# A change to a kernel

A Trainium2 kernel in raw Bass. Each change is traced through the code before it is run; then its result is given, and at the end why.

## The inputs

From the reference program:

~~~python
kernel_name = 'mk_early_fusion_d2_tok_img256_r4_ecc6dc'
~~~

The reference program's inputs, by name, type and shape:

~~~text
x: float32 [8, 1, 1024, 64]
txt: float32 [8, 32, 64]
L0_tok_d_gamma_batched: float32 [1024, 1024]
L0_tok_Wq: float32 [64, 64]
L0_tok_bq: float32 [64]
L0_tok_Wk: float32 [64, 64]
L0_tok_bk: float32 [64]
L0_tok_Wv: float32 [64, 64]
L0_tok_bv: float32 [64]
L0_tok_Wo: float32 [64, 64]
L0_tok_bo: float32 [64]
L0_tok_prelu_a: float32 []
L0_attn_qkv_w: float32 [64, 192]
L0_attn_qkv_b: float32 [192]
L0_attn_proj_w: float32 [64, 64]
L0_attn_proj_b: float32 [64]
L0_attn_rpb_table: float32 [127, 8]
L0_ffn_gate_w: float32 [64, 16]
L0_ffn_gate_b: float32 [16]
L0_ffn_w1: float32 [16, 64, 128]
L0_ffn_b1: float32 [16, 128]
L0_ffn_w2: float32 [16, 128, 64]
L0_ffn_b2: float32 [16, 64]
L0_ffn_gamma: float32 [64]
L0_ffn_beta: float32 [64]
L1_attn_Wq: float32 [64, 64]
L1_attn_Wkv: float32 [128, 64]
L1_attn_Wproj: float32 [64, 64]
L1_attn_bproj: float32 [64]
L1_ffn_ln1_w: float32 [64]
L1_ffn_ln2_w: float32 [64]
L1_ffn_wq: float32 [64, 64]
L1_ffn_wk: float32 [32, 64]
L1_ffn_wv: float32 [32, 64]
L1_ffn_wo: float32 [64, 64]
L1_ffn_router_w: float32 [8, 64]
L1_ffn_w1: float32 [8, 170, 64]
L1_ffn_w2: float32 [8, 64, 170]
L1_ffn_w3: float32 [8, 170, 64]
~~~

## The kernel

This version passes the check below. Parts that the changes do not touch are left out, as marked.

~~~python
from contextlib import ExitStack
import numpy as np
import concourse.bass as bass
from concourse import mybir
F32 = mybir.dt.float32
BF16 = mybir.dt.bfloat16
U32 = mybir.dt.uint32
ALU = mybir.AluOpType
ACT = mybir.ActivationFunctionType
AX = mybir.AxisListType
P = 128
B = 8
TX = 1024
TT = 32
N = TX + TT
C = 64
NT = 9
FULL = 8
NPAD = NT * P
BANK = 512
# ... lines 21 to 24 left out
class Names:
    def __init__(self, nc, ctx, const, stage):
        self.nc, self.ctx, self.const, self.stage = nc, ctx, const, stage
        self.side = ("left", "right")[const["building"] % 2]
    def sb(self, name, shape, dt=F32):
        return self.ctx.enter_context(self.nc.sbuf_tensor(f"{self.stage}_{name}", shape, dt, side=self.side))
    def sems(self, *names):
        held, made = self.const["held"][self.const["building"]]
        new = [held.enter_context(self.nc.semaphore(f"{self.stage}_{n}")) for n in names]
        made.extend(new)
        return new
    def pool_dma(self, const, n):
        return [const["ctx"].enter_context(self.nc.semaphore(f"{self.stage}_pool_dma{i}")) for i in range(n)]
# ... lines 38 to 92 left out
    parts = const["early"].get((no + 1, who), {})
    if slot in parts:
# ... lines 95 to 106 left out
def apart(eng, const):
    eng.sem_inc(const["passed"], 1)
def build_constants(pool, const):
    zeroed, made = const["zeroed"], const["made"]
    pool.memset(const["eye"][:, :], 0.0).then_inc(zeroed, 1)
    pool.memset(const["eye16"][:, :], 0.0).then_inc(zeroed, 1)
    pool.wait_ge(zeroed, 2)
# ... lines 114 to 116 left out
def at_least(eng, sem, value):
    if not isinstance(value, int) or value > 0:
        eng.wait_ge(sem, value)
def by_two(eng, step):
    step(0, 0, True, False)
    for it in range(0, (B - 2) // 2):
        for u in range(2):
            step(it * 2 + (1 + u), (1 + u) % 2, False, False)
    step(B - 1, (B - 1) % 2, False, True)
# ... lines 126 to 131 left out
def arrived(eng, sems, b, par, n=1):
    eng.wait_ge(sems[par], (b // 2 + 1) * 16 * n if isinstance(b, int) else (b - par) * 8 * n + 16 * n)
def token_mix(nc, a, const, ps, h_out):
    nt = FULL
# ... lines 136 to 138 left out
    place = {"activate": 1, "y_turn": 2, "x_turn": 3, "qk": 5, "v": 9, "rest": 7, "stack": 10}
    ACC, SIDE = (2, 3), (5, 6, 7)
    QK_BANK, V_BANK = (7, 5, 6, 7), 5
    with ExitStack() as ctx:
        nm = Names(nc, ctx, const, "mix")
        gam = nm.sb("gam", [P, nt, TX])
        gamT = nm.sb("gamT", [P, nt, TX])
# ... lines 146 to 154 left out
        x = nm.sb("x", [P, 2, nt, C])
        xrest = nm.sb("xrest", [P, nt, C])
        xs = nm.sb("xs", [P, nt, 4, C], BF16)
        x1 = nm.sb("x1", [P, TX], BF16)
        x2 = nm.sb("x2", [P, TX], BF16)
        hi2 = nm.sb("hi2", [P, 2, BANK], BF16)
        rest2 = nm.sb("rest2", [P, 4, BANK])
        mid2 = nm.sb("mid2", [P, 2, BANK], BF16)
        q1 = nm.sb("q1", [P, 2, TX], BF16)
        q2 = nm.sb("q2", [P, 2, TX], BF16)
        kA = nm.sb("kA", [P, 2, TX], BF16)
# ... lines 166 to 176 stand in the diff
                 "yt_mm", "res_made", "stored", "txt_out")
        S = dict(zip(names, nm.sems(*names)))
        x_in = nm.sems("x_in0", "x_in1")
        gam_in = nm.sems("gam_in0", "gam_in1")
        GT = (*range(0, NS, 2), *range(1, NS, 2))
        block = const["block"]
        h_img = h_out.rearrange("(b n) c -> b n c", n=N)
        def beside(b, par, first, last, n, end_parts, front_parts):
            for at, part in end_parts:
                if at == n and not first:
                    part(b - 1, 1 - par)
# ... lines 188 to 204 left out
        def _(sp):
            enter(sp, const, "sp")
            def load(b, par):
                sp.dma_start(x[:, par, :, :], a["x"][bass.ds(b, 1), 0].rearrange("b (t p) c -> p (b t) c", p=P))\
                    .then_inc(x_in[par], 16)
            load(0, 0)
            for i in range(nt):
                sp.dma_start(gam[:, i, :], a["L0_tok_d_gamma_batched"][i * P:(i + 1) * P, :]).then_inc(gam_in[i // 4], 16)
# ... lines 213 to 217 left out
            sp.wait_ge(S["rest_made"], 1)
            load(2, 0)
            sp.dma_start(h_img[:, TX:N, :], a["txt"]).then_inc(S["txt_out"], 16)
            for it in range(0, (B - 4) // 2):
                for u in range(2):
                    b = it * 2 + u
                    store(b)
                    sp.wait_ge(S["rest_made"], b + 2)
                    load(b + 3, (u + 1) % 2)
            sp.wait_ge(S["rest_made"], B - 2)
# ... lines 228 to 233 left out
        def _(pool):
            enter(pool, const, "pool")
            def front(b, par):
                pool.wait_ge(S["hi_made"], b + 1)
                pool.tensor_tensor(xrest[:, :, :], x[:, par, :, :], xs[:, :, 0, :], ALU.subtract).then_inc(S["rest_made"], 1)
                pool.wait_ge(S["mid_made"], b + 1)
                pool.tensor_tensor(xs[:, :, 2, :], xrest[:, :, :], xs[:, :, 1, :], ALU.subtract).then_inc(S["low_made"], 1)
# ... lines 241 to 306 left out
            def step(b, par, first, last):
                for n in range(NS):
                    scores(b, par, n + 2, last)
                    if n % 2:
                        weigh(b, par, n // 2)
                    beside(b, par, first, last, n, end_parts, front_parts)
# ... lines 313 to 344 left out
        def _(act):
# ... lines 346 to 359 left out
            def front(b, par):
# ... lines 361 to 366 left out
                def mid(i):
                    act.wait_ge(S["qrest_made"], b * 4 + i + 1)
                    dst = mid2[:, i, :] if i < 2 else kB[:, par, (i % 2) * BANK:(i % 2 + 1) * BANK]
                    act.activation(dst, rest2[:, i, :], ACT.Identity).then_inc(S["qmid_made"], 1)
                for i in range(4):
                    act.wait_ge(S["qk_mm"], b * 4 + i + 1)
                    dst = hi2[:, i, :] if i < 2 else kA[:, par, (i % 2) * BANK:(i % 2 + 1) * BANK]
# ... lines 374 to 388 left out
            def step(b, par, first, last):
                if not first:
                    end(b - 1, 1 - par)
                    end_rows(b - 1, 1 - par)
                if not last:
                    front(b + 1, 1 - par)
                if b + 2 < B:
                    split(b + 2, par)
# ... lines 397 to 423 left out
        def _(dve):
            enter(dve, const, "dve")
            def rest(i):
                def part(b, par):
                    dve.wait_ge(S["qhi_made"], b * 4 + i + 1)
                    src = hi2[:, i, :] if i < 2 else kA[:, par, (i % 2) * BANK:(i % 2 + 1) * BANK]
# ... lines 430 to 447 left out
            def values(b, par):
                dve.wait_ge(S["v_mm"], b + 1)
                dve.tensor_tensor(v[:, par, :, :], ps[:, V_BANK, :].rearrange("p (t c) -> p t c", c=C),
                                  bv[:, :].unsqueeze(1).broadcast_to([P, nt, C]), ALU.add).then_inc(S["v_made"], 1)
            def activate(b, par):
                dve.wait_ge(S["y_cp"], b + 1)
                dve.tensor_scalar(neg[:, :], y[:, :], 0.0, slope[:, 0:1], ALU.min, ALU.mult).then_inc(S["neg_made"], 1)
                dve.wait_ge(S["neg_made"], b + 1)
                at_least(dve, S["yt_mm"], b)
                dve.scalar_tensor_tensor(yact[:, :], y[:, :], 0.0, neg[:, :], ALU.max, ALU.add).then_inc(S["y_act"], 1)
# ... lines 458 to 460 left out
            def step(b, par, first, last):
                for n in range(NS):
                    dve.wait_ge(S["s_mm"], b * NS + n + 1)
                    at_least(dve, S["pv_mm"], b * nt + n // 2 - 1)
                    dve.tensor_tensor(g[:, n % 4, :], ps[:, n % 2, :], gamT[:, n // 2, (n % 2) * BANK:(n % 2 + 1) * BANK],
                                      ALU.mult).then_inc(S["g_made"], 1)
                    beside(b, par, first, last, n, end_parts, front_parts)
# ... lines 468 to 470 left out
            dve.tensor_tensor(wr[:, :], wf[:, :], wA[:, :], ALU.subtract).then_inc(S["wr_made"], 1)
            dve.wait_ge(S["wb_made"], 1)
            dve.tensor_tensor(wC[C:P, :], wr[C:P, :], wB[C:P, :], ALU.subtract).then_inc(S["wc_made"], 1)
# ... lines 474 to 480 left out
            for i in range(4):
                rest(i)(0, 0)
# ... lines 483 to 492 left out
            by_two(dve, step)
# ... lines 494 to 497 left out
def ln_scale(dve, stats, var, rstd, sq, sems, k, n):
    var_made, root_made, rstd_made = sems
    dve.tensor_scalar(var[:, 0:n], stats[:, 0:n, 1], LN_EPS, None, ALU.add).then_inc(var_made, 1)
    dve.wait_ge(root_made, k + 1)
    dve.reciprocal(rstd[:, 0:n], sq[:, 0:n]).then_inc(rstd_made, 1)
def heads_prep(nc, a, const, ps, h_in, qt_d, kt_d, v_d, vt_d):
    H, D = 8, 8
    R = 64
    with ExitStack() as ctx:
        nm = Names(nc, ctx, const, "pre")
        h = nm.sb("h", [P, 2, NT, C])
        bst = nm.sb("bst", [P, NT, 6])
        stats = nm.sb("stats", [P, NT, 2])
# ... lines 511 to 524 stand in the diff
        t126r = nm.sb("t126r", [P, 2, H])
        (w_in, w_scaled, zeroed, ones_set, t_in, t_split, consts_set, st_made, agg_made, var_made, tail_set, half_set,
         rstd_made, xn_made, xt_mm, xt_cp, qkv_mm, hi_made, rest_made, qmid_made, kmid_made, low_made, qt_mm, qt_cp, kt_cp,
         tail_cp, vt_made, q_out, k_out, vt_out) = nm.sems(
            "w_in", "w_scaled", "zeroed", "ones_set", "t_in", "t_split", "consts_set", "st_made", "agg_made",
            "var_made", "tail_set", "half_set", "rstd_made", "xn_made", "xt_mm", "xt_cp", "qkv_mm", "hi_made", "rest_made",
# ... lines 531 to 536 stand in the diff
        def tiles(m):
            return 2 if m < NB - 1 else 1
        def parts(x, m, slot0, n, step=1):
            t = x[:, 2 * m:2 * m + tiles(m), :].rearrange("p t (h r) -> p (t h) r", r=R)
            t = t[:, :, (1 + slot0) * D:7 * D].rearrange("p a (s d) -> p a s d", d=D)
            return t[:, :, 0:(n - 1) * step + 1:step, :]
        arrived_rows = const["ready_of"][const["building"] - 1]
        def ready(sp, b):
            for x in (q_out, k_out, vt_out):
                sp.wait_ge(x, 16 * (b + 1))
            sp.wait_ge(v_out[b % 2], 16 * (b // 2 + 1))
        const["ready_of"][const["building"]] = ready
        def load(sp, b, par):
            arrived_rows(sp, b)
            src = h_b[bass.ds(b, 1), :, :]
            sp.dma_start(h[:, par, 0:FULL, :], src[:, 0:TX, :].rearrange("b (t p) c -> p (b t) c", p=P)).then_inc(h_in_s[par], 16)
            for r in (0, TT):
                sp.dma_start(h[r:r + TT, par, FULL, :], src[:, TX:N, :].rearrange("b n c -> (b n) c")).then_inc(h_in_s[par], 16)
        def measure(dve, b, par):
            arrived(dve, h_in_s, b, par, 3)
            for t in range(NT):
                st = dve.bn_stats(bst[:, t, :], h[:, par, t, :])
            st.then_inc(st_made, 1)
            dve.wait_ge(st_made, b + 1)
            apart(dve, const)
            for t in range(NT):
                st = dve.bn_aggr(stats[:, t, :], bst[:, t, :])
            st.then_inc(agg_made, 1)
            dve.wait_ge(agg_made, b + 1)
            dve.tensor_scalar(var[:, :], stats[:, :, 1], LN_EPS, None, ALU.add).then_inc(var_made, 1)
# ... lines 567 to 575 stand in the diff
            sp.dma_start(w[0:C, :], a["L0_attn_qkv_w"]).then_inc(w_in, 16)
            sp.dma_start(w[C:C + 1, :], a["L0_attn_qkv_b"].rearrange("(o c) -> o c", o=1)).then_inc(w_in, 16)
            sp.dma_start(t126[:, :], a["L0_attn_rpb_table"][126:127, :].broadcast_to([P, H])).then_inc(t_in, 16)
            load(sp, 1, 1)
        const["early"][const["building"], "dve"] = {1: lambda dve: measure(dve, 0, 0), 2: lambda dve: norm(dve, 0, 0)}
        yield fetch
        @block.sync
# ... lines 583 to 668 stand in the diff
                    if c >= 3:
                        if c % 2:
                            pe.wait_ge(qt_cp, b * 4 + (c - 3) // 2 + 1)
# ... lines 672 to 719 stand in the diff
                                        ps[s * TT:(s + 1) * TT, 3 + NB - 1, 2 * C:3 * C]
                                        .rearrange("p (h d) -> p h d", d=D)[:, s:H:2, :], ACT.Identity)
# ... lines 722 to 803 stand in the diff
    stage = "cau"
    U = 4
    PPB = kt_d.shape[1]
    pairs = B * PPB
    RM = 96
    MR = 8
    D = 16
    DV = D + 1
    RING, MRING, QT = 4, 3, 3
    groups = []
    for t in range(3):
# ... lines 815 to 821 left out
    group_of = [n for n, (_, g) in enumerate(groups) for _ in g]
    third_last = [max(n for n, (t, _) in enumerate(groups) if t == x) for x in range(3)]
    maxes = []
    for j in range(FULL):
        n = -(-(j + 1) * P // BANK)
# ... lines 827 to 830 left out
    side = ([("max", 1, m) for m in range(AHEAD, NM)] + [("max", 2, m) for m in range(BETWEEN)]
            + [("turn", 1, w) for w in range(QT)] + [("max", 2, m) for m in range(BETWEEN, AHEAD)])
    assert len(side) % MRING == 0
    cut = [len(side) * c // NU for c in range(NU + 1)]
    with ExitStack() as ctx:
        nm = Names(nc, ctx, const, stage)
        qT = nm.sb("qT", [P, U, 2, N], BF16)
        kT = nm.sb("kT", [P, U, N], BF16)
# ... lines 839 to 848 left out
        (set_up, mpart_set, ms_set, mask_set, s_mm, p_made, pv_mm, o_cp, mx_mm, mx_red, m_row, m_hi, m_r1, m_mid, c_made,
         t_mm, t_cp) = nm.sems(
# ... lines 851 to 853 left out
        loads = nm.sems("load0", "load1", "load2", "load3")
# ... lines 855 to 870 left out
        def load(sp, it, u):
            bi, pp = pair_of(it, u)
            if pp == 0:
                arrived_heads(sp, (it * U + u) // PPB)
            for dst, src in ((qT[:, u, :, :], qt_d[bi, pp].rearrange("b w p n -> p (b w) n")),
                             (kT[:, u, :], kt_d[bi, pp].rearrange("b p n -> (b p) n")),
                             (v[:, u, :, :, :], v_d[bi, pp].rearrange("b p (t s d) -> (b p) t s d", t=NT, s=2)),
                             (vt[:, u, :, :], vt_d[bi].rearrange("b p (h d) -> (b p) h d", d=32)[:, 2 * pp:2 * pp + 2, :])):
                sp.dma_start(dst, src).then_inc(loads[u], 16)
# ... lines 880 to 895 left out
        def _(pool):
# ... lines 897 to 905 left out
            def step(it):
                for u in range(U):
                    pool.wait_ge(o_cp, (it * U + u + 1) * 3)
                    for g in range(4):
                        s, par = g // 2, g % 2
                        bi, pp = pair_of(it, u)
                        r = (2 * pp + s) * DV
                        dst = o_d[bi, par, r:r + DV, :].rearrange("b p n -> (b p) n")
                        pool.dma_start(dst, o[32 * g:32 * g + DV, u % 2, :]).then_inc(stored[u % 2], 16)
# ... lines 915 to 917 left out
        def _(pe):
# ... lines 919 to 948 left out
            def turn(w, slot):
                bank = ps[:, 4 + slot, :].bitcast(BF16)
                if w == QT - 1:
                    mm = pe.transpose(bank[:, 0:2 * TT], ms[0:2 * TT, FULL, 0:P], eye[0:2 * TT, 0:2 * TT])
                else:
                    for t in range(FULL):
                        mm = pe.transpose(bank[:, t * P:(t + 1) * P], ms[:, t, w * P:(w + 1) * P], eye[:, :])
                mm.then_inc(t_mm, 1)
            def side_step(it, u, pos, last):
# ... lines 958 to 960 left out
                k, slot = it * U + u, (u + ahead) % U
# ... lines 962 to 1106 left out
            def step(it, last):
                for u in range(U - 1 if last else U):
                    make(it * U + u + 1, (u + 1) % U)
# ... lines 1110 to 1112 left out
def attend_heads(nc, a, const, ps, qt_d, kt_d, v_d, vt_d, o_d, corner):
# ... lines 1114 to 1117 left out
    D = 8
    DV = D + 1
# ... lines 1120 to 1134 left out
    cut = [len(side) * c // NU for c in range(NU + 1)]
    with ExitStack() as ctx:
        nm = Names(nc, ctx, const, stage)
        qT = nm.sb("qT", [P, U, N], BF16)
        mz = nm.sb("mz", [P, 2, NT, P], BF16)
        kT = nm.sb("kT", [P, U, N], BF16)
# ... lines 1141 to 1225 left out
        def _(pool):
# ... lines 1227 to 1231 left out
            def step(it):
                for u in range(U):
                    pool.wait_ge(o_cp, (it * U + u + 1) * 3)
                    for g in range(4):
                        s, par = g // 2, g % 2
                        r = (2 * u + s) * DV
                        dst = o_d[bass.ds(it, 1), par, r:r + DV, :].rearrange("b p n -> (b p) n")
                        pool.dma_start(dst, o[32 * g:32 * g + DV, u % 2, :]).then_inc(stored[u % 2], 16)
# ... lines 1240 to 1242 left out
        def _(pe):
# ... lines 1244 to 1276 left out
            def turn(w, u, pos):
# ... lines 1278 to 1285 left out
            def side_step(it, u, pos, last):
# ... lines 1287 to 1289 left out
                k, slot = it * U + u, (u + ahead) % U
# ... lines 1291 to 1442 left out
            def step(it, last):
                for u in range(U - 1 if last else U):
                    make(it * U + u + 1)
# ... lines 1446 to 1449 left out
def project(nc, a, const, ps, stage, heads, D, o_d, w_in_d, bias_d, res_d, h_out, least=None):
    NO = o_d.shape[1]
    DV = D + 1
    HR = heads * DV
    OB, RB = 3, 4
    with ExitStack() as ctx:
        nm = Names(nc, ctx, const, stage)
# ... lines 1457 to 1464 left out
        res = nm.sb("res", [P, RB, NT, C])
# ... lines 1466 to 1479 left out
        parts = ((0, C), (C, HR))
        arrived_heads = const["ready_of"][const["building"] - 1]
        def load(eng, b):
            arrived_heads(eng, b)
            at_least(eng, S["sum_made" if NO == 2 else "ot_mm"], b - OB + 1)
            for r0, r1 in parts:
                eng.dma_start(o[r0:r1, b % OB, :, :], o_d[bass.ds(b, 1), :, r0:r1, :].rearrange("b e r n -> r (b e) n"))\
                    .then_inc(o_in[b % OB], 16)
# ... lines 1488 to 1557 left out
        def _(pe):
            enter(pe, const, "pe")
            def front(b, par):
# ... lines 1561 to 1565 left out
                for t in range(NT):
                    src = osum[:, par, t * P:t * P + rows(t)] if NO == 2 else o[:, b % OB, 0, t * P:t * P + rows(t)]
# ... lines 1568 to 1570 left out
            def turn(b, par):
# ... lines 1572 to 1665 left out
def moe(nc, a, const, ps, stage, relu, E, h_in, outer, h_out, gate_w, gate_b, norm_w, w1_d, b1_d, w3_d, w2_d, b2_d,
# ... lines 1667 to 1683 left out
    with ExitStack() as ctx:
        nm = Names(nc, ctx, const, stage)
# ... lines 1686 to 1699 left out
        stats = nm.sb("stats", [P, MT, 2])
        var = nm.sb("var", [P, MT])
        half = nm.sb("half", [P, MT])
        rstd = nm.sb("rstd", [P, MT])
        cen = nm.sb("cen", [P, MT, C])
        xn = nm.sb("xn", [P, 2, MT, C])
# ... lines 1706 to 1734 left out
        res = nm.sb("res", [P, MT, C])
# ... lines 1736 to 1744 left out
        WB, SIDE, ACC = 4, 6, 7
# ... lines 1746 to 1772 left out
        def load(sp, k, par):
            arrived_rows(sp, ((k + 1) * MN - 1) // N)
            for s in range(2):
                sp.dma_start(tiles_of(h[:, par, :, :], s), rows_of(h_in, k, s)).then_inc(h_sem[par], 16)
# ... lines 1777 to 1801 left out
        def norm(dve, j, par):
# ... lines 1803 to 1806 left out
                dve.tensor_tensor(xn[:, par, :, :], cen[:, :, :], scale, ALU.mult).then_inc(S["xn_made"], 1)
            else:
                dve.tensor_tensor(cen[:, :, :], h[:, par, :, :], scale, ALU.mult).then_inc(S["cen_made"], 1)
# ... lines 1810 to 1875 left out
        def _(pool):
# ... lines 1877 to 1888 left out
            def root(j, par):
                pool.wait_ge(S["var_made"], j + 1)
                pool.tensor_tensor(rstd[:, :], var[:, :], half[:, :], ALU.pow).then_inc(S["rstd_made"], 1)
# ... lines 1892 to 1907 left out
            def step(k, par, first, last):
                for n in range(NH):
                    beside(k, par, first, last, n, end_parts, route_parts)
                    if last and n == 7:
                        early(pool, const, "pool", 1)
# ... lines 1913 to 2069 left out
        def _(dve):
            enter(dve, const, "dve")
            def top_(j, par):
                made(dve, j, "lg_mm")
                got = ps[:, SIDE, 0:MT * E].rearrange("p (t e) -> p t e", e=E)
# ... lines 2075 to 2174 left out
            def step(k, par, first, last):
                for n in range(NH):
                    m, r = hr(n), (par * NH + n) % RING
                    src, bank = act1, WB
                    dve.wait_ge(S["act_made"], k * NH + n + 1)
                    dve.wait_ge(S["wb_mm"], k * NH + n + 1)
                    if not relu:
# ... lines 2182 to 2185 left out
                        src, bank = sw, 2
# ... lines 2187 to 2214 left out
def expert_units(nc, a, const, ps, stage, h_in, outer, h_out, gate_w, norm_w, w1_d, w3_d, w2_d, sel_d):
    E, EP, E3 = 8, 4, 24
    UN = 3 * EP
# ... lines 2218 to 2234 left out
    with ExitStack() as ctx:
        nm = Names(nc, ctx, const, stage)
# ... lines 2237 to 2248 left out
        rstd = nm.sb("rstd", [P, MT])
        cen = nm.sb("cen", [P, MT, C])
        xn = nm.sb("xn", [P, 2, MT, C])
# ... lines 2252 to 2274 left out
        res = nm.sb("res", [P, MT, C])
# ... lines 2276 to 2288 left out
        def at(step, offset):
            j, rest = divmod(step - offset, UN)
# ... lines 2291 to 2304 left out
        def load(sp, j, par):
            arrived_rows(sp, (j * 2 * EN + 2 * en(j) - 1) // N)
            for s in range(2):
                sp.dma_start(tiles_of(h[:, par, :, :], j, s), rows_of(h_in, j, s)).then_inc(h_sem[par], 16)
        def stats(dve, j):
# ... lines 2310 to 2351 left out
        def _(pool):
# ... lines 2353 to 2360 left out
            def norm(j):
# ... lines 2362 to 2393 left out
        def _(pe):
# ... lines 2395 to 2429 left out
            def first(n):
# ... lines 2431 to 2602 left out
def linear_attn(nc, a, const, ps, h_in, o_d):
    H, D = 8, 8
    DV = D + 1
    with ExitStack() as ctx:
        nm = Names(nc, ctx, const, "lin")
        h = nm.sb("h", [P, 2, NT, C])
        bst = nm.sb("bst", [P, NT, 6])
        stats = nm.sb("stats", [P, NT, 2])
        var = nm.sb("var", [P, NT])
        half = nm.sb("half", [P, NT])
        rstd = nm.sb("rstd", [P, NT])
        xn = nm.sb("xn", [P, NT, C])
# ... lines 2615 to 2640 left out
        def load(sp, b, par):
            arrived_rows(sp, b)
            bi = bass.ds(b, 1)
            sp.dma_start(h[:, par, 0:FULL, :], h_b[bi, 0:TX, :].rearrange("b (t p) c -> p (b t) c", p=P)).then_inc(h_sem[par], 16)
            sp.dma_start(h[0:TT, par, FULL, :], h_b[bi, TX:N, :].rearrange("b n c -> (b n) c")).then_inc(h_sem[par], 16)
        def made(dve, k, name):
            dve.wait_ge(S[name], k + 1)
        def measure(dve, b, par):
# ... lines 2649 to 2659 left out
        def norm(dve, b, par):
            made(dve, b, "rstd_made")
            at_least(dve, S["xt_mm"], b * 3)
            for t in range(NT):
                dve.tensor_scalar(xn[:, t, :], h[:, par, t, :], stats[:, t, 0:1], rstd[:, t:t + 1], ALU.subtract,
                                  ALU.mult).then_inc(S["xn_made"], 1)
        def root(pool, b):
            pool.wait_ge(S["var_made"], b + 1)
            pool.tensor_tensor(rstd[:, :], var[:, :], half[:, :], ALU.pow).then_inc(S["rstd_made"], 1)
            pool.wait_ge(S["rstd_made"], b + 1)
# ... lines 2670 to 2690 left out
            def step(b, par, more):
                if more:
                    sp.wait_ge(S["xn_made"], (b + 1) * NT)
                    load(sp, b + 2, par)
# ... lines 2695 to 2711 left out
            def turn(b):
                for t in range(NT):
                    pe.wait_ge(S["xn_made"], b * NT + t + 1)
                    apart(pe, const)
                    mm = pe.transpose(ps[0:C, 3 + t // 4, (t % 4) * P:(t % 4) * P + rows(t)], xn[0:rows(t), t, :],
                                      const["eye"][0:rows(t), 0:rows(t)])
                    if t % 4 == 3 or t == NT - 1:
                        mm.then_inc(S["xt_mm"], 1)
# ... lines 2720 to 2751 left out
            def copy_turned(b):
                at_least(act, S["q_mm"], b * 3)
                for c in range(3):
                    n = min(4 * P, N - 4 * c * P)
                    act.wait_ge(S["xt_mm"], b * 3 + c + 1)
                    act.activation(xT[:, 4 * c * P:4 * c * P + n], ps[0:C, 3 + c, 0:n], ACT.Identity)\
                        .then_inc(S["xt_cp"], 1)
# ... lines 2759 to 2814 left out
def causal_prep(nc, a, const, ps, h_in, u_d, qt_d, kt_d, v_d, vt_d):
    HQ, HK, D = 4, 2, 16
    HR = HQ + HK
    with ExitStack() as ctx:
        nm = Names(nc, ctx, const, "cpr")
        h = nm.sb("h", [P, 2, NT, C])
        bst = nm.sb("bst", [P, NT, 6])
        stats = nm.sb("stats", [P, NT, 2])
# ... lines 2823 to 2825 left out
        rstd = nm.sb("rstd", [P, 2, NT])
# ... lines 2827 to 2829 left out
        xn = nm.sb("xn", [P, NT, C])
        nw = nm.sb("nw", [C, 1])
        cen = nm.sb("cen", [P, NT, C])
# ... lines 2833 to 2842 left out
        qs = nm.sb("qs", [P, NT, HQ, P], BF16)
        ks = nm.sb("ks", [P, NT, HK, P], BF16)
        qT = nm.sb("qT", [P, 2, HQ, N], BF16)
        kT = nm.sb("kT", [P, 2, HK, N], BF16)
# ... lines 2847 to 2860 left out
        XT, QKV, TURN = 0, 2, 5
# ... lines 2862 to 2869 left out
        def slots(x, slot0, n, step=1):
# ... lines 2871 to 2878 left out
        def load(sp, b, par):
            arrived_rows(sp, b)
            bi = bass.ds(b, 1)
            sp.dma_start(h[:, par, 0:FULL, :], h_b[bi, 0:TX, :].rearrange("b (t p) c -> p (b t) c", p=P)).then_inc(h_sem[par], 16)
            for r in (0, TT):
                sp.dma_start(h[r:r + TT, par, FULL, :], h_b[bi, TX:N, :].rearrange("b n c -> (b n) c")).then_inc(h_sem[par], 16)
# ... lines 2885 to 3030 left out
            def root(b):
                act.wait_ge(S["var_made"], b + 1)
                act.activation(sq[:, 0, :], var[:, 0, :], ACT.Sqrt).then_inc(S["root_made"], 1)
# ... lines 3034 to 3208 left out
    tiles = -(-hidden // P)
# ... lines 3210 to 3217 left out
    rest = np.zeros((rows_, experts_, C), np.float32)
# ... lines 3219 to 3258 left out
def program(nc, a, out):
    with ExitStack() as ctx:
        ps = ctx.enter_context(nc.psum_tensor("ps", [P, 8, BANK], F32))
        const = {
            "eye": ctx.enter_context(nc.sbuf_tensor("eye", [P, P], F32)),
            "eye16": ctx.enter_context(nc.sbuf_tensor("eye16", [P, P], BF16)),
            "ctx": ctx,
            "passed": ctx.enter_context(nc.semaphore("passed")),
            "tidied": ctx.enter_context(nc.semaphore("tidied")),
            "zeroed": ctx.enter_context(nc.semaphore("cst_zeroed")),
            "made": ctx.enter_context(nc.semaphore("cst_made")),
# ... lines 3270 to 3275 left out
        qt_d = dram("qt_d", [B, 4, P, N], BF16)
        kt_d = dram("kt_d", [B, 4, P, N], BF16)
# ... lines 3278 to 3336 left out
~~~

## The check

Each version is built for the chip and then run in the instruction-level simulator with its race detector on. The run must end, and the outputs must be finite and agree with the reference within bounds. A version can fail by a data race, a semaphore race, a deadlock, NaN or inf, wrong values, a read of memory that it has not written, or a refusal by the build. The simulator fills memory that was never written with NaN and refuses most reads of bytes that still belong to an earlier tile.

## Change 1, to the kernel above

~~~diff
--- before.py
+++ after.py
@@ -166,11 +166,9 @@
         kB = nm.sb("kB", [P, 2, TX], BF16)
         kC = nm.sb("kC", [P, 2, TX], BF16)
         v = nm.sb("v", [P, 2, nt, C])
-        g = nm.sb("g", [P, 4, BANK])
-        y = nm.sb("y", [P, BANK])
-        neg = nm.sb("neg", [P, BANK])
-        yact = nm.sb("yact", [P, BANK])
-        res = nm.sb("res", [P, nt, C])
+        g = gam[:, 0:2, :].rearrange("p a (b n) -> p (a b) n", b=2)
+        y, neg = gam[:, 2, 0:BANK], gam[:, 2, BANK:2 * BANK]
+        yact, res = gam[:, 3, 0:BANK], gam[:, 3, BANK:2 * BANK].rearrange("p (t c) -> p t c", c=C)
         names = ("w_in", "gt_mm", "gt_cp", "gt_cp_act", "wv_mm", "wv_cp", "wa_made", "wr_made", "wb_made", "wc_made",
                  "hi_made", "rest_made", "mid_made", "low_made", "xt_mm", "xt_cp", "qk_mm", "qhi_made", "qrest_made",
                  "qmid_made", "stacks_made", "v_mm", "v_made", "s_mm", "g_made", "pv_mm", "y_cp", "neg_made", "y_act",
@@ -511,14 +509,15 @@
         var = nm.sb("var", [P, NT])
         half = nm.sb("half", [P, NT])
         rstd = nm.sb("rstd", [P, NT])
+        cen = nm.sb("cen", [P, NT, C])
         xn = nm.sb("xn", [P, NT, C])
         xT = nm.sb("xT", [C + 1, NPAD])
         w = nm.sb("w", [C + 1, 3 * C])
-        qs = nm.sb("qs", [P, NT, H * R], BF16)
-        ks = nm.sb("ks", [P, NT, H * R], BF16)
+        qs, ks = ([x[:, i, :, :] for i in range(2)] for x in (nm.sb("qs", [P, 2, NT, H * R], BF16),
+                                                              nm.sb("ks", [P, 2, NT, H * R], BF16)))
         rest = nm.sb("rest", [P, 5, 2, 2 * C])
         qT = nm.sb("qT", [P, 4, N], BF16)
-        kT = nm.sb("kT", [P, 4, N], BF16)
+        kT = nm.sb("kT", [P, 2, 4, N], BF16)
         v = nm.sb("v", [P, 2, H // 2, NT, 2, D + 1])
         vt = nm.sb("vt", [64, H, D + 1])
         t126 = nm.sb("t126", [P, H])
@@ -531,6 +530,7 @@
             "qmid_made", "kmid_made", "low_made", "qt_mm", "qt_cp", "kt_cp", "tail_cp", "vt_made", "q_out", "k_out", "vt_out")
         h_in_s = nm.sems("h_in0", "h_in1")
         v_out = nm.sems("v_out0", "v_out1")
+        cen_made, stack_zeroed = nm.sems("cen_made", "stack_zeroed")
         block = const["block"]
         h_b = h_in.rearrange("(b n) c -> b n c", n=N)
         NB = 5
@@ -567,9 +567,11 @@
         def norm(dve, b, par):
             dve.wait_ge(rstd_made, b + 1)
             at_least(dve, xt_mm, b * 3)
-            for t in range(NT):
-                dve.tensor_scalar(xn[:, t, :], h[:, par, t, :], stats[:, t, 0:1], rstd[:, t:t + 1], ALU.subtract,
-                                  ALU.mult).then_inc(xn_made, 1)
+            dve.tensor_tensor(cen[:, :, :], h[:, par, :, :], stats[:, :, 0:1].broadcast_to([P, NT, C]), ALU.subtract)\
+                .then_inc(cen_made, 1)
+            dve.wait_ge(cen_made, b + 1)
+            dve.tensor_tensor(xn[:, :, :], cen[:, :, :], rstd[:, :].unsqueeze(2).broadcast_to([P, NT, C]), ALU.mult)\
+                .then_inc(xn_made, 1)
         def fetch(sp):
             sp.wait_ge(tail_set, 1)
             load(sp, 0, 0)
@@ -583,86 +585,93 @@
         def _(sp):
             enter(sp, const, "sp")
             first_loads(sp, const)
-            sp.wait_ge(xn_made, NT)
-            load(sp, 2, 0)
-            def step(b, par):
-                if b == 3:
+            for b in range(2):
+                sp.wait_ge(cen_made, b + 1)
+                load(sp, b + 2, b)
+            def store_turned(b, par):
+                sp.wait_ge(qt_cp, b * 4 + 4)
+                apart(sp, const)
+                sp.wait_ge(tail_cp, b * 2 + 2)
+                sp.dma_start(qt_d[bass.ds(b, 1)].rearrange("b u p n -> p (b u) n"), qT[:, :, :]).then_inc(q_out, 16)
+                sp.wait_ge(kt_cp, b * 4 + 4)
+                sp.dma_start(kt_d[bass.ds(b, 1)].rearrange("b u p n -> p (b u) n"), kT[:, par, :, :]).then_inc(k_out, 16)
+            for b in range(B):
+                par = b % 2
+                if b == 4:
                     ahead(sp, const)
-                if b + 3 < B:
-                    sp.wait_ge(xn_made, (b + 2) * NT)
-                    load(sp, b + 3, 1 - par)
+                if b > 0:
+                    store_turned(b - 1, 1 - par)
                 sp.wait_ge(hi_made, (b + 1) * NB)
                 sp.wait_ge(vt_made, b + 1)
                 sp.dma_start(v_d[bass.ds(b, 1)].rearrange("b p n -> (b p) n"),
                              v[:, par, :, :, :, :].rearrange("p u t s d -> p (u t s d)")).then_inc(v_out[par], 16)
                 sp.dma_start(vt_d[bass.ds(b, 1)].rearrange("b p n -> p (b n)"), vt[:, :, :].rearrange("p h d -> p (h d)")).then_inc(vt_out, 16)
-                sp.wait_ge(qt_cp, b * 4 + 4)
-                apart(sp, const)
-                sp.wait_ge(tail_cp, b * 2 + 2)
-                sp.dma_start(qt_d[bass.ds(b, 1)].rearrange("b u p n -> p (b u) n"), qT[:, :, :]).then_inc(q_out, 16)
-                sp.wait_ge(kt_cp, b * 4 + 4)
-                sp.dma_start(kt_d[bass.ds(b, 1)].rearrange("b u p n -> p (b u) n"), kT[:, :, :]).then_inc(k_out, 16)
-            for b in range(B):
-                step(b, b % 2)
+                if b + 4 < B:
+                    sp.wait_ge(cen_made, b + 3)
+                    load(sp, b + 4, par)
+            store_turned(B - 1, (B - 1) % 2)
         @block.gpsimd
         def _(pool):
             enter(pool, const, "pool")
             pool.memset(h[:, :, FULL, :], 0.0).then_inc(tail_set, 1)
             pool.memset(half[:, :], -0.5).then_inc(half_set, 1)
-            pool.memset(qs[:, :, :], 0.0).then_inc(zeroed, 1)
-            pool.memset(ks[:, :, :], 0.0).then_inc(zeroed, 1)
+            for x in (*qs, *ks):
+                pool.memset(x, 0.0).then_inc(stack_zeroed, 1)
             pool.wait_ge(half_set, 1)
             def root(b):
                 pool.wait_ge(var_made, b + 1)
                 pool.tensor_tensor(rstd[:, :], var[:, :], half[:, :], ALU.pow).then_inc(rstd_made, 1)
                 pool.wait_ge(rstd_made, b + 1)
+            pool.memset(v[:, :, :, :, :, D:D + 1].rearrange("p b u t s o -> p (b u t s) o"), 1.0).then_inc(ones_set, 1)
+            pool.wait_ge(stack_zeroed, 4)
+            for i in range(2):
+                pool.memset(ks[i].rearrange("p t (h r) -> p t h r", r=R)[:, :, :, 0:3], 1.0).then_inc(ones_set, 1)
+                pool.memset(qs[i].rearrange("p t (h r) -> p t h r", r=R)[:, :, :, 3:6], 1.0).then_inc(ones_set, 1)
             root(0)
-            pool.wait_ge(zeroed, 4)
-            pool.memset(v[:, :, :, :, :, D:D + 1].rearrange("p b u t s o -> p (b u t s) o"), 1.0).then_inc(ones_set, 1)
-            qh = qs[:, :, :].rearrange("p t (h r) -> p t h r", r=R)
-            kh = ks[:, :, :].rearrange("p t (h r) -> p t h r", r=R)
-            pool.memset(kh[:, :, :, 0:3], 1.0).then_inc(ones_set, 1)
-            pool.memset(qh[:, :, :, 3:6], 1.0).then_inc(ones_set, 1)
-            pool.wait_ge(ones_set, 5)
+            pool.wait_ge(ones_set, 7)
             tidy(pool, const)
             root(1)
             for b in range(0, B):
+                if b == 0:
+                    root(2)
                 for m in range(NB):
                     n = tiles(m)
                     pool.wait_ge(rest_made, b * 2 * NB + 2 * m + 1)
                     apart(pool, const)
                     src = rest[:, m, 0, 0:n * C].rearrange("p (a d) -> p a d", d=D)
-                    pool.tensor_copy(parts(qs, m, 3, 2), src.unsqueeze(2).broadcast_to([P, n * H, 2, D]))\
+                    pool.tensor_copy(parts(qs[b % 2], m, 3, 2), src.unsqueeze(2).broadcast_to([P, n * H, 2, D]))\
                         .then_inc(qmid_made, 1)
-                if b + 2 < B:
-                    root(b + 2)
                 pool.wait_ge(qmid_made, (b + 1) * NB)
+                if b + 3 < B:
+                    root(b + 3)
         @block.tensor
         def _(pe):
             enter(pe, const, "pe")
-            pe.wait_ge(zeroed, 4)
+            pe.wait_ge(zeroed, 2)
             pe.wait_ge(w_in, 32)
             pe.wait_ge(w_scaled, 1)
-            pe.wait_ge(consts_set, 3)
+            pe.wait_ge(consts_set, 6)
             def turn(b):
-                at_least(pe, tail_cp, b * 2 - 2)
-                at_least(pe, kt_cp, b * 4 - 4)
+                at_least(pe, tail_cp, (b - 1) * 2)
+                at_least(pe, qt_cp, (b - 1) * 4)
+                at_least(pe, kt_cp, (b - 1) * 4)
+                pe.wait_ge(xn_made, b + 1)
                 for c in range(3):
                     for t in range(4 * c, min(4 * c + 4, NT)):
-                        pe.wait_ge(xn_made, b * NT + t + 1)
-                        apart(pe, const)
                         mm = pe.transpose(ps[0:C, c, (t % 4) * P:(t % 4 + 1) * P], xn[:, t, :], const["eye"][:, :])
                     mm.then_inc(xt_mm, 1)
-            def step(b, par, first, last):
+            def heads(b):
                 for m in range(NB):
                     pe.wait_ge(xt_cp, b * 3 + m // 2 + 1)
+                    at_least(pe, rest_made, (b - 1) * 2 * NB + 2 * m + 2 if b else 0)
+                    if m == NB - 1:
+                        at_least(pe, vt_made, b)
                     for t in range(2 * m, 2 * m + tiles(m)):
                         mm = pe.matmul(ps[:, 3 + m, (t % 2) * 3 * C:(t % 2 + 1) * 3 * C], xT[:, t * P:(t + 1) * P],
                                        w[:, :], start=True, stop=True)
                     mm.then_inc(qkv_mm, 1)
-                if not last:
-                    turn(b + 1)
-                    pe.wait_ge(xt_cp, b * 3 + 6)
+            def stacks(b, par):
+                at_least(pe, xt_cp, min(b + 3, B) * 3)
                 pe.wait_ge(low_made, (b + 1) * 2 * NB)
                 bank = [ps[:, i, :].bitcast(BF16) for i in range(3)]
                 for c in range(9):
@@ -672,48 +681,62 @@
                         else:
                             pe.wait_ge(kt_cp, b * 4 + (c - 3) // 2 + 1)
                     if c < 8:
-                        src, u = (ks if c % 2 else qs), c // 2
+                        src, u = (ks[par] if c % 2 else qs[par]), c // 2
                         for t in range(FULL):
                             mm = pe.transpose(bank[c % 3][:, t * P:(t + 1) * P], src[:, t, u * P:(u + 1) * P],
                                               const["eye16"][:, :])
                     else:
                         apart(pe, const)
-                        for s, src in enumerate((qs, ks)):
+                        for s, src in enumerate((qs[par], ks[par])):
                             for u in range(4):
                                 o = (4 * s + u) * TT
                                 mm = pe.transpose(bank[c % 3][:, o:o + TT], src[0:TT, FULL, u * P:(u + 1) * P],
                                                   const["eye16"][0:TT, 0:TT])
                     mm.then_inc(qt_mm, 1)
             turn(0)
-            by_two(pe, step)
+            heads(0)
+            turn(1)
+            for b in range(B):
+                if b + 1 < B:
+                    heads(b + 1)
+                if b + 2 < B:
+                    turn(b + 2)
+                stacks(b, b % 2)
         @block.scalar
         def _(act):
             enter(act, const, "act")
-            act.wait_ge(ones_set, 5)
+            act.wait_ge(ones_set, 7)
             def copy_turned(b, chunks=range(3)):
                 at_least(act, qkv_mm, b * NB)
                 for c in chunks:
                     n = min(4, NT - 4 * c) * P
                     act.wait_ge(xt_mm, b * 3 + c + 1)
                     act.activation(xT[0:C, 4 * c * P:4 * c * P + n], ps[0:C, c, 0:n], ACT.Identity).then_inc(xt_cp, 1)
-            def step(b, par, first, last):
-                at_least(act, qt_mm, b * 9)
-                if not first:
-                    at_least(act, v_out[par], b // 2 * 16)
+            def high(b, par, m):
+                n = tiles(m)
+                act.wait_ge(qkv_mm, b * NB + m + 1)
+                for j in range(n):
+                    for s, (x, slot0, step) in enumerate(((qs[par], 0, 1), (ks[par], 1, 2))):
+                        src = ps[:, 3 + m, j * 3 * C + s * C:j * 3 * C + (s + 1) * C].rearrange("p (h d) -> p h d", d=D)
+                        dst = parts(x, m, slot0, 3, step)[:, j * H:(j + 1) * H, :, :]
+                        act.activation(dst, src.unsqueeze(2).broadcast_to([P, H, 3, D]), ACT.Identity)
+                src = ps[:, 3 + m, 0:n * 3 * C].rearrange("p (t c) -> p t c", c=3 * C)[:, :, 2 * C:3 * C]\
+                    .rearrange("p t (u s d) -> p t u s d", s=2, d=D)
+                for s in range(2):
+                    mm = act.activation(v[:, par, :, 2 * m:2 * m + n, s, 0:D].rearrange("p u t d -> p t u d"),
+                                        src[:, :, :, s, :], ACT.Identity)
+                mm.then_inc(hi_made, 1)
+            def copy_keys(b, par, u):
+                at_least(act, k_out, (b - 1) * 16)
+                act.wait_ge(qt_mm, b * 9 + 2 * u + 2)
+                act.activation(kT[:, par, u, 0:TX], ps[:, (2 * u + 1) % 3, :].bitcast(BF16), ACT.Identity).then_inc(kt_cp, 1)
+            def step(b, par):
+                at_least(act, qt_mm, (b - 1) * 9)
+                at_least(act, v_out[par], b // 2 * 16)
                 for m in range(NB):
-                    n = tiles(m)
-                    act.wait_ge(qkv_mm, b * NB + m + 1)
-                    for j in range(n):
-                        for s, (x, slot0, step) in enumerate(((qs, 0, 1), (ks, 1, 2))):
-                            src = ps[:, 3 + m, j * 3 * C + s * C:j * 3 * C + (s + 1) * C].rearrange("p (h d) -> p h d", d=D)
-                            dst = parts(x, m, slot0, 3, step)[:, j * H:(j + 1) * H, :, :]
-                            act.activation(dst, src.unsqueeze(2).broadcast_to([P, H, 3, D]), ACT.Identity)
-                    src = ps[:, 3 + m, 0:n * 3 * C].rearrange("p (t c) -> p t c", c=3 * C)[:, :, 2 * C:3 * C]\
-                        .rearrange("p t (u s d) -> p t u s d", s=2, d=D)
-                    for s in range(2):
-                        mm = act.activation(v[:, par, :, 2 * m:2 * m + n, s, 0:D].rearrange("p u t d -> p t u d"),
-                                            src[:, :, :, s, :], ACT.Identity)
-                    mm.then_inc(hi_made, 1)
+                    high(b, par, m)
+                    if b > 0 and m < 4:
+                        copy_keys(b - 1, 1 - par, m)
                 act.wait_ge(vt_out, b * 16)
                 for s in range(2):
                     mm = act.activation(vt[s * TT:(s + 1) * TT, s:H:2, 0:D],
@@ -722,82 +745,95 @@
                 mm.then_inc(vt_made, 1)
                 for m in range(NB):
                     n = tiles(m)
-                    if not last and 1 <= m < 4:
-                        copy_turned(b + 1, (m - 1,))
                     act.wait_ge(rest_made, b * 2 * NB + 2 * m + 2)
                     src = rest[:, m, 1, 0:n * C].rearrange("p (a d) -> p a d", d=D)
-                    act.activation(parts(ks, m, 2, 2, 2), src.unsqueeze(2).broadcast_to([P, n * H, 2, D]), ACT.Identity)\
+                    act.activation(parts(ks[par], m, 2, 2, 2), src.unsqueeze(2).broadcast_to([P, n * H, 2, D]), ACT.Identity)\
                         .then_inc(kmid_made, 1)
-                act.wait_ge(k_out, b * 16)
-                for u in range(4):
-                    act.wait_ge(qt_mm, b * 9 + 2 * u + 2)
-                    act.activation(kT[:, u, 0:TX], ps[:, (2 * u + 1) % 3, :].bitcast(BF16), ACT.Identity).then_inc(kt_cp, 1)
+                if b + 2 < B:
+                    copy_turned(b + 2)
             copy_turned(0)
-            by_two(act, step)
+            copy_turned(1)
+            for b in range(B):
+                step(b, b % 2)
+            for u in range(4):
+                copy_keys(B - 1, (B - 1) % 2, u)
         @block.vector
         def _(dve):
             enter(dve, const, "dve")
             not_early(dve, const, "dve")
             dve.memset(vt[:, :, :], 0.0).then_inc(zeroed, 1)
             dve.memset(xT[C:C + 1, :], 1.0).then_inc(zeroed, 1)
-            dve.wait_ge(zeroed, 4)
+            dve.wait_ge(zeroed, 2)
             for s in range(2):
                 dve.memset(vt[s * TT:(s + 1) * TT, s:H:2, D:D + 1], 1.0).then_inc(ones_set, 1)
             dve.wait_ge(w_in, 32)
             dve.tensor_scalar(w[:, 0:C], w[:, 0:C], float(D) ** -0.5, None, ALU.mult).then_inc(w_scaled, 1)
             dve.wait_ge(t_in, 16)
-            dve.wait_ge(ones_set, 5)
-            kh = ks[:, :, :].rearrange("p t (h r) -> p t h r", r=R)
+            dve.wait_ge(ones_set, 7)
+            kh = [x.rearrange("p t (h r) -> p t h r", r=R) for x in ks]
             src = t126[:, :]
             for i in range(3):
-                dve.tensor_copy(kh[:, :, :, 3 + i:4 + i], src.unsqueeze(1).unsqueeze(3).broadcast_to([P, NT, H, 1]))\
-                    .then_inc(consts_set, 1)
-                dve.wait_ge(consts_set, i + 1)
+                for x in kh:
+                    dve.tensor_copy(x[:, :, :, 3 + i:4 + i], src.unsqueeze(1).unsqueeze(3).broadcast_to([P, NT, H, 1]))\
+                        .then_inc(consts_set, 1)
+                dve.wait_ge(consts_set, 2 * i + 2)
                 if i < 2:
-                    dve.tensor_tensor(t126r[:, i, :], src, kh[:, 0, :, 3 + i], ALU.subtract).then_inc(t_split, 1)
+                    dve.tensor_tensor(t126r[:, i, :], src, kh[0][:, 0, :, 3 + i], ALU.subtract).then_inc(t_split, 1)
                     dve.wait_ge(t_split, i + 1)
                     src = t126r[:, i, :]
             def low(b, m):
                 n = tiles(m)
-                for s, (x, got, slot, has) in enumerate(((qs, 5, 5, 3), (ks, 0, 0, 2))):
+                for s, (x, got, slot, has) in enumerate(((qs[b % 2], 5, 5, 3), (ks[b % 2], 0, 0, 2))):
                     dve.wait_ge((qmid_made, kmid_made)[s], b * NB + m + 1)
                     dve.tensor_tensor(parts(x, m, slot, 1)[:, :, 0, :],
                                       rest[:, m, s, 0:n * C].rearrange("p (a d) -> p a d", d=D),
                                       parts(x, m, has, 1)[:, :, 0, :], ALU.subtract).then_inc(low_made, 1)
-            def step(b, par, first, last):
+            def difference(b, par, m):
+                n = tiles(m)
+                dve.wait_ge(hi_made, b * NB + m + 1)
+                if m == NB - 1:
+                    dve.wait_ge(vt_made, b + 1)
+                for s, (x, has) in enumerate(((qs[par], 0), (ks[par], 1))):
+                    at_least(dve, low_made, (b - 1) * 2 * NB + 2 * m + s + 1)
+                    got = ps[:, 3 + m, 0:n * 3 * C].rearrange("p (t c) -> p t c", c=3 * C)[:, :, s * C:(s + 1) * C]
+                    dve.tensor_tensor(rest[:, m, s, 0:n * C].rearrange("p (t h d) -> p t h d", t=n, d=D),
+                                      got.rearrange("p t (h d) -> p t h d", d=D),
+                                      parts(x, m, has, 1)[:, :, 0, :].rearrange("p (t h) d -> p t h d", t=n),
+                                      ALU.subtract).then_inc(rest_made, 1)
+            def copy_queries(b, u):
+                dve.wait_ge(q_out, b * 16)
+                dve.wait_ge(qt_mm, b * 9 + 2 * u + 1)
+                dve.tensor_copy(qT[:, u, 0:TX], ps[:, (2 * u) % 3, :].bitcast(BF16)).then_inc(qt_cp, 1)
+            def copy_last(b, par):
+                dve.wait_ge(qt_mm, b * 9 + 9)
+                at_least(dve, k_out, (b - 1) * 16)
+                for s, x in enumerate((qT, kT[:, par, :, :])):
+                    dve.tensor_copy(x[:, :, TX:N], ps[:, 2, :].bitcast(BF16)[:, s * 4 * TT:(s + 1) * 4 * TT]
+                                    .rearrange("p (u n) -> p u n", u=4)).then_inc(tail_cp, 1)
+            def step(b, par):
+                for m in range(NB):
+                    if b > 0 and m < 4:
+                        copy_queries(b - 1, m)
+                    if b > 0 and m == 4:
+                        copy_last(b - 1, 1 - par)
+                    difference(b, par, m)
+                if b == 0:
+                    measure(dve, 2, 0)
                 if b + 2 < B:
-                    measure(dve, b + 2, par)
-                for m in range(NB):
-                    n = tiles(m)
-                    dve.wait_ge(hi_made, b * NB + m + 1)
-                    if m == NB - 1:
-                        dve.wait_ge(vt_made, b + 1)
-                    for s, (x, has) in enumerate(((qs, 0), (ks, 1))):
-                        at_least(dve, low_made, (b - 1) * 2 * NB + 2 * m + s + 1)
-                        got = ps[:, 3 + m, 0:n * 3 * C].rearrange("p (t c) -> p t c", c=3 * C)[:, :, s * C:(s + 1) * C]
-                        dve.tensor_tensor(rest[:, m, s, 0:n * C].rearrange("p (t h d) -> p t h d", t=n, d=D),
-                                          got.rearrange("p t (h d) -> p t h d", d=D),
-                                          parts(x, m, has, 1)[:, :, 0, :].rearrange("p (t h) d -> p t h d", t=n),
-                                          ALU.subtract).then_inc(rest_made, 1)
+                    norm(dve, b + 2, par)
                 for m in range(NB):
                     low(b, m)
-                dve.wait_ge(q_out, b * 16)
-                for u in range(4):
-                    dve.wait_ge(qt_mm, b * 9 + 2 * u + 1)
-                    dve.tensor_copy(qT[:, u, 0:TX], ps[:, (2 * u) % 3, :].bitcast(BF16)).then_inc(qt_cp, 1)
-                    if u == 3 and b + 2 < B:
-                        norm(dve, b + 2, par)
-                dve.wait_ge(qt_mm, b * 9 + 9)
-                dve.wait_ge(k_out, b * 16)
-                for s, x in enumerate((qT, kT)):
-                    dve.tensor_copy(x[:, :, TX:N], ps[:, 2, :].bitcast(BF16)[:, s * 4 * TT:(s + 1) * 4 * TT]
-                                    .rearrange("p (u n) -> p u n", u=4)).then_inc(tail_cp, 1)
+                if b + 3 < B:
+                    measure(dve, b + 3, 1 - par)
                 if b in (4, 5, 6):
                     early(dve, const, "dve", b - 3)
             measure(dve, 1, 1)
             norm(dve, 1, 1)
             for b in range(B):
-                step(b, b % 2, b == 0, b == B - 1)
+                step(b, b % 2)
+            for u in range(4):
+                copy_queries(B - 1, u)
+            copy_last(B - 1, (B - 1) % 2)
         yield ready
 MASKED = -1e30
 def attend_causal(nc, a, const, ps, qt_d, kt_d, v_d, vt_d, o_d):
~~~

### Trace

1. Hunks in order.
- Mix: `g`, `y`, `neg`, `yact`, `res` become views of `gam[:, 0:4]` instead of five tensors.
- Pre tensors: `cen` is new, `qs` and `ks` become lists of two slots, `kT` gets two slots.
- Semaphores: `cen_made` and `stack_zeroed` are added.
- `norm`: nine instructions become two. `xn_made` now rises by 1 per batch, and `cen_made` by 1.
- SP: loads run further ahead, and `store_turned` trails by one batch.
- Pool: zeroing and ones cover both slots, `root(0)` moves later, `root` runs three ahead.
- PE: `step` splits into `heads`, `turn`, `stacks` in a new order. PSUM banks 0 to 2 are shared by `turn` and `stacks`, banks 3 to 7 hold `heads`.
- ACT and DVE: key and query copies of batch b move into step b+1.

2. Mix views. `gam[:, 0:2, :]` is [128, 2, 1024], viewed as [128, 4, 512]; `gam[:, 3, 512:1024]` with c=64 gives t=8, which equals `nt`. The shapes hold. Does a `g` write meet a transpose that still reads `gam`? DVE writes `g` after `dve.wait_ge(S["s_mm"], ...)`, and the Trainium skill states that matmuls finish in program order on TensorE. So the write is ordered if every `gam` transpose is issued before the first score. The PE setup lines are left out, so this remains open.

3. Space. Mix releases 8192 + 4 × 2048 = 16384 bytes per partition. Pre adds 2304 (`cen`) + 9216 × 2 (`qs`, `ks`) + 8448 (`kT`) = 29184. Several mix tensors stand in omitted lines, so no total can be formed.

4. Constants. `ones_set` gets 1 from `v`, 4 from the two-slot loop and 2 from DVE on `vt`, which is 7. All waits say 7. `stack_zeroed` gets 4 memsets and a wait of 4. `zeroed` keeps only DVE's two, and PE and DVE wait for 2. `consts_set` gets 3 × 2 = 6, with waits 2, 4, 6 on DVE and 6 on PE. Every byte of both slots is zeroed before its ones are written, and `act.wait_ge(ones_set, 7)` precedes the first `high`.

5. `norm` and `root`. Does `root(b+3)` overwrite `rstd` under `norm(b+2)`? It waits `var_made`, b+4, raised by `measure(b+3)`, which DVE issues after `norm(b+2)`; the skill gives VectorE a strict FIFO queue. `var` is safe as well: `measure(b+3)` follows `norm`'s `dve.wait_ge(rstd_made, b + 1)`. `cen` is read under `cen_made`. Broadcasting `stats[:, :, 0:1]` and `rstd` gives two SBUF inputs starting at partition 0, which is legal.

6. SP loads. `load(2, 0)` waits `cen_made` 1, `load(3, 1)` waits 2. At b=0 the loop waits `cen_made` 3 and issues `load(4, 0)`; at b=3 it waits 6 and issues `load(7, 1)`. Each wait covers the last reader of that `h` slot, since `measure` precedes `norm` on DVE. `measure(4)` in DVE step 1 needs `load(4)`, which depends only on step 0. No cycle here.

7. PE, first trips. `turn(0)`: all three count waits have the value (0-1)·k < 0, which `at_least` skips; it waits `xn_made` 1. `heads(0)` waits `xt_cp` 1 to 3. `turn(1)`: (1-1)·k = 0, skipped; `xn_made` 2 comes from `norm(1)`, which needs `xt_mm` 3. `heads(0)` has already seen `xt_cp` 3, so banks 0 to 2 have been read out.

8. PE loop, b=0. `heads(1)` waits `xt_cp` 4 to 6 and `rest_made` 2, 4, ..., 10 with `vt_made` 1 at m=4. `copy_turned(1)` needs `qkv_mm` 5, raised by `heads(0)`; the differences of batch 0 need `hi_made` and `vt_made` from ACT step 0. All of that can happen.

9. Next instruction group in the same trip: `if b + 2 < B: turn(b + 2)`, then `stacks(b, b % 2)`. So `turn(2)` stands before `stacks(0)`. Its waits are `at_least(pe, tail_cp, (b - 1) * 2)` = 2, `qt_cp` = 4, `kt_cp` = 4. Who raises these? `tail_cp` is raised only in `copy_last`, after `dve.wait_ge(qt_mm, b * 9 + 9)`, which is 9 for batch 0. `qt_cp` rises only in `copy_queries` after `qt_mm` 1, 3, 5, 7. `kt_cp` rises only in `copy_keys` after `qt_mm` 2, 4, 6, 8. And `qt_mm` is raised only by `mm.then_inc(qt_mm, 1)` inside `stacks`.

10. Could any `qt_mm` come before `turn(2)`? The sequence on PE is `turn(0)`, `heads(0)`, `turn(1)`, `heads(1)`, `turn(2)`, `stacks(0)`. No `stacks` call precedes it, and PE reads its instructions in order, so `qt_mm` is 0. `tail_cp` stays at 0 while PE waits for 2.

11. Does the removed code show what the count meant? There `turn(b+1)` ran before the stacks of b with `tail_cp, b * 2 - 2`, so for argument 1 it asked 0 and for argument 2 it asked 2, already given by batch 0's stacks. Now `turn` runs a further batch ahead, but the factor still asks for batch b-1, that is, for stacks not yet issued. The count is one batch too large for the new order.

12. The rest of the circle. DVE finishes `difference(0)`, measures 2, runs `norm(2)` (`xt_mm` 6 is there from `turn(1)`), the low parts and `measure(3)`, then enters step 1 and stops in `copy_queries(0, 0)` on `qt_mm` 1. ACT stops no later than `copy_turned(2)` at the end of step 0, on `xt_mm` 7, which is `turn(2)`'s. SP then waits in `store_turned(0)` on `qt_cp` 4. Nothing outside can release PE.

13. Remaining places. `stacks` asks `xt_cp` of min(b+3, B)·3, that is 9 at b=0: this protects banks 0 to 2 but again follows `turn(2)`. Two-slot `qs`, `ks` reuse after two batches is covered by `at_least(act, qt_mm, (b - 1) * 9)`. `kT` slot reuse waits `k_out` (b-1)·16. These close and do not alter the circle.

14. Weighing. The circle PE → `tail_cp` → DVE → `qt_mm` → PE is closed on every schedule at the first loop trip of pre. What could come earlier is a build refusal for space, or a mix race over `gam` in the omitted PE setup; neither is shown by printed lines. The forecast is that the run stops with PE waiting in `turn(2)`.

Verdict before the run: it deadlocks (chance of passing: 3 in 100).

### Result

The version deadlocked.

~~~text
DeadlockException: Deadlock detected!
simulate(): machine quiescent with 18 timeline(s) still parked — deadlock:
  core 0 I-2489: parked on SemWait { wait: SyncWait { sync_type: semaphore, id: 169, ant_name: Some("pre_qt_cp"), wait_mode: sem_ge_imm, wait_value: Some(4), wait_reg: None }, receive_overhead_ns: 0 }
  core 0 I-2643: parked on SemWait { wait: SyncWait { sync_type: semaphore, id: 164, ant_name: Some("pre_rest_made"), wait_mode: sem_ge_imm, wait_value: Some(11), wait_reg: None }, receive_overhead_ns: 8 }
  core 0 I-2831: parked on SemWait { wait: SyncWait { sync_type: semaphore, id: 171, ant_name: Some("pre_tail_cp"), wait_mode: sem_ge_imm, wait_value: Some(2), wait_reg: None }, receive_overhead_ns: 12 }
  core 0 I-3740: parked on SemWait { wait: SyncWait { sync_type: semaphore, id: 160, ant_name: Some("pre_xt_mm"), wait_mode: sem_ge_imm, wait_value: Some(7), wait_reg: None }, receive_overhead_ns: 8 }
[cut]
~~~

## Trying a fix

Steps 9 to 11 found it: `tail_cp` 2 is PE in `turn(2)`, `xt_mm` 7 is ACT, `qt_cp` 4 is SP; the list is cut. `turn(b)` must ask for b-2 batches. `k_out` likewise has one batch slack; if that lets two stores share increments, SP must separate them.

~~~diff
--- before.py
+++ after.py
@@ -595,4 +595,5 @@
                 sp.dma_start(qt_d[bass.ds(b, 1)].rearrange("b u p n -> p (b u) n"), qT[:, :, :]).then_inc(q_out, 16)
                 sp.wait_ge(kt_cp, b * 4 + 4)
+                at_least(sp, k_out, b * 16)
                 sp.dma_start(kt_d[bass.ds(b, 1)].rearrange("b u p n -> p (b u) n"), kT[:, par, :, :]).then_inc(k_out, 16)
             for b in range(B):
@@ -653,7 +654,7 @@
             pe.wait_ge(consts_set, 6)
             def turn(b):
-                at_least(pe, tail_cp, (b - 1) * 2)
-                at_least(pe, qt_cp, (b - 1) * 4)
-                at_least(pe, kt_cp, (b - 1) * 4)
+                at_least(pe, tail_cp, (b - 2) * 2)
+                at_least(pe, qt_cp, (b - 2) * 4)
+                at_least(pe, kt_cp, (b - 2) * 4)
                 pe.wait_ge(xn_made, b + 1)
                 for c in range(3):
~~~

`turn(2)` now skips its three counts, and `turn(3)` asks for batch 0's copies, whose `stacks(0)` PE has already issued. `heads(b+1)` still proves the previous turn was read out. The SP wait orders each key store after the previous one, so a smaller count on `k_out` cannot be filled by a later store; it waits only on a store already issued. The `gam` views rest on left-out lines and remain the main risk. Chance of passing: 80 in 100.

The patched version passed the check.

The run confirms that the deadlock is gone and the outputs agree; the patched version was not run on a chip. The patch cures it and keeps the deeper pipeline. It gives up the overlap of two key stores. "SP must separate them" is too strong: a pair by parity, as `v_out` has, would also do.

## Why change 1 failed

An engine cannot wait for what follows from its own later instruction; the rule comes from the code, where PE runs its stream in order. The passing kernel asked `b * 2 - 2` too, but ran `turn(b + 1)` before the stacks of b, so batch b-1's stacks already stood before that wait. A chip would hang too (not run).

The trace in hindsight. The forecast was right; steps 9 and 10 decided it. Step 11 gave the exact excess of one batch, but one detail of it is false: in `turn(b)` the value `(b - 1) * 2` covers b-1 batches, the last of which is batch b-2, not b-1. The conclusion stands.

Step 12 left out Pool, whose wait follows from the same circle.

Step 13 counted the `k_out` wait as closed without asking whether the next key store's increments could fill it. No run reported a fault there.

Steps 2 (the `gam` views) and 3 (space) stayed open on left-out lines. The patched version keeps both and passed the check, so the build found the space and the race detector reported no race over `gam`; the left-out lines that order the views are still not shown, and nothing was run on a chip.

To carry over. When a software pipeline is deepened so that a stage runs further ahead, recompute each of that stage's wait counts, from the first trip on, and check that every instruction of the waiting engine on which the awaited increment depends stands earlier in that engine's stream.
